# A change to a kernel

A Trainium2 kernel in Tile for eight cores. Each change is traced through the code before it is run; then its result is given, and at the end why.

## The inputs

From the reference program:

~~~python
kernel_name = 'mk_adj_preln_d1_adj_1024_567e30'
_drawn_inputs = setup_float32
def setup_float32(seed: int = 0):
    np.random.seed(seed)
    _w = jnp.asarray
    def _rec_inputs():
        import jax
        import jax.numpy as jnp
        _gk = jax.random.key(0)
        x = -0.0003929 + 0.9999 * jax.random.normal(jax.random.fold_in(_gk, 1), (32, 512, 1024), jnp.float32)
        _a = jax.random.bernoulli(jax.random.fold_in(_gk, 2), 0.0625, (512, 512))
        _a = jnp.logical_or(_a, jnp.swapaxes(_a, -1, -2))
        _a = jnp.logical_or(_a, jnp.eye(512, dtype=bool))
        _af = _a.astype(jnp.float32)
        _af = _af * jax.random.uniform(jax.random.fold_in(_gk, 3), (512, 512), jnp.float32, 0.05, 0.198159)
        adj = _af
        return x, adj
    x, adj = _rec_inputs()
    def _L0_gnn_setup():
        import jax, jax.numpy as jnp
        import numpy as np
        NEG_SLOPE = 0.01
        key = jax.random.key(0)
        k1, k2, k3, k4, k5 = jax.random.split(key, 5)
        B, C, N, O = (32, 512, 1024, 512)
        x = jax.random.normal(k1, (B, C, N), dtype=jnp.float32)
        wq = jax.random.normal(k2, (C,), dtype=jnp.float32) * (1.0 / np.sqrt(C))
        wk = jax.random.normal(k3, (C,), dtype=jnp.float32) * (1.0 / np.sqrt(C))
        wm = jax.random.normal(k4, (O, C), dtype=jnp.float32) * (1.0 / np.sqrt(C))
        bm = jax.random.normal(k5, (O,), dtype=jnp.float32) * 0.01
        return {'x': x, 'wq': wq, 'wk': wk, 'wm': wm, 'bm': bm}
    _L0_gnn_all = _L0_gnn_setup()
    _L0_gnn_in = {k: v for k, v in _L0_gnn_all.items() if k in ('wq', 'wk', 'bm', )}
    del _L0_gnn_all
    return {
        "x": x,
        "adj": adj,
        "L0_gnn_wq": _L0_gnn_in["wq"],
        "L0_gnn_wk": _L0_gnn_in["wk"],
        "L0_gnn_bm": _L0_gnn_in["bm"],
    }
def setup_float32(seed=0):
    import zlib
    import numpy as np
    out = dict(_drawn_inputs(seed))
    spreads = {}
    factors = {'L0_gnn_wq': 8.0, 'L0_gnn_wk': 8.0, 'L0_gnn_bm': 8.0}
    for name, (base, spread) in spreads.items():
        noise = np.random.default_rng([zlib.crc32(name.encode()), seed]).standard_normal(out[name].shape)
        drawn = base * np.exp(spread * noise) if base else spread * noise
        out[name] = jnp.asarray(drawn.astype(out[name].dtype))
    for name, factor in factors.items():
        out[name] = (out[name] * factor).astype(out[name].dtype)
    return out
def setup_inputs():
    return {k: jnp.asarray(v).astype(jnp.bfloat16) for k, v in setup_float32(0).items()}
~~~

## The kernel

This version passes the check below.

~~~python
import concourse.bass as bass
from concourse import mybir, masks
from concourse.libnrt import (TRN2_NUM_CORES_PER_NODE as NODE, PhysicalAddress,
    get_dma_mask_from_physical, logical_to_physical_core_id)
BF = mybir.dt.bfloat16
F32 = mybir.dt.float32
ET = mybir.EngineType
ALU = mybir.AluOpType
ACT = mybir.ActivationFunctionType
AX = mybir.AxisListType
NB = 4
SLOTS = 3
def input_shard_spec():
    return {"x": (("core_a", "core_b", "hbm"), None, None)}
def route(arm, src, dst):
    base = arm.logical - arm.logical % 8
    node4 = arm.node_id_4 & 1
    ps = logical_to_physical_core_id(base + src, node4, trn_type="TRN2")
    pd = logical_to_physical_core_id(base + dst, node4, trn_type="TRN2")
    pa = PhysicalAddress.from_phys(pd)
    return pa.rid, pa.pnc, get_dma_mask_from_physical(ps, pd)
class Rot:
    def __init__(self, tiles):
        self.t, self.i = tiles, 0
    def __call__(self):
        r = self.t[self.i % len(self.t)]
        self.i += 1
        return r
def kernel(tc, ins, outs):
    nc = tc.nc
    x, adj, out = ins["x"], ins["adj"], outs[0]
    wq, wk, bm = ins["L0_gnn_wq"], ins["L0_gnn_wk"], ins["L0_gnn_bm"]
    V, S, T = nc.vector, nc.scalar, nc.tensor
    with tc.sbuf_pool(name="sbuf", bufs=1) as pool, tc.psum_pool(name="ps", bufs=1) as pp, tc.manual_schedule(engines={ET.PE, ET.DVE, ET.Activation, ET.SP}):
        def sb(name, shape, dt=BF):
            return pool.tile(shape, dt, name=name)
        xt = [sb(f"xt{b}", [128, 4, 1024]) for b in range(NB)]
        adjn = sb("adjn", [128, 4, 512])
        wrow = sb("wrow", [12, 128])
        land = [[sb(f"land{s}_{k}", [128, 1024]) for k in range(SLOTS)] for s in range(1, 8)]
        for j in range(4):
            nc.sync.dma_start(out=xt[0][:, j, :], in_=x[0].rearrange("(j p) n -> p j n", p=128)[:, j, :])
        S.preload_act_table_set("natural_log_exp_and_others")
        for i, w in enumerate((wq, wk, bm)):
            nc.sync.dma_start(out=wrow[4 * i:4 * i + 4, :], in_=w.rearrange("(j p) -> j p", p=128))
        nc.sync.dma_start(out=adjn[:], in_=adj.rearrange("(j p) c -> p j c", p=128))
        for b in range(1, NB):
            nc.sync.dma_start(out=xt[b][:], in_=x[b].rearrange("(j p) n -> p j n", p=128))
        warm = sb("warm", [128, 512])
        V.memset(warm[:], 0.0)
        ident = sb("ident", [128, 128], F32)
        identb = sb("identb", [128, 128])
        sel = sb("sel", [128, 4, 128])
        selt = sb("selt", [128, 4], F32)
        ones = sb("ones", [1, 128], F32)
        comb = sb("comb", [128, 128])
        epst = sb("epst", [128, 1], F32)
        masks.make_identity(nc, ident[:])
        nc.gpsimd.memset(ones[:], 1.0)
        nc.gpsimd.memset(comb[:], 1.0 / 32)
        nc.gpsimd.memset(epst[:], 1e-5)
        V.tensor_copy(out=identb[:], in_=ident[:])
        def consts():
            for jj in range(4):
                V.tensor_reduce(out=selt[:, jj:jj + 1], in_=ident[:, jj:jj + 109:36], axis=AX.X, op=ALU.add)
            V.tensor_copy(out=sel[:], in_=selt[:, :, None].broadcast_to([128, 4, 128]))
        P = [pp.tile([128, 512], F32, name=f"bank{i}") for i in range(8)]
        rot = Rot(P)
        adjT = sb("adjT", [128, 4, 512])
        wT = sb("wT", [128, 12], F32)
        def prep(j):
            p = P[4 + j]
            for oo in range(4):
                T.matmul(p[:, 128 * oo:128 * oo + 128], adjn[:, oo, 128 * j:128 * j + 128], identb[:], start=True, stop=True)
        def prep_sc(j, act):
            d = D[0]
            if act:
                S.activation(out=d["adjs"][:, j, :], in_=P[4 + j][:], func=ACT.Copy, scale=d["rs"][:, j:j + 1])
            else:
                V.tensor_scalar(out=d["adjs"][:, j, :], in0=P[4 + j][:], scalar1=d["rs"][:, j:j + 1], scalar2=None, op0=ALU.mult)
        def prep_ev(j, act):
            if act:
                S.activation(out=adjT[:, j, :], in_=P[4 + j][:], func=ACT.Copy)
            else:
                V.tensor_copy(out=adjT[:, j, :], in_=P[4 + j][:])
        def prep_w():
            T.matmul(P[3][:, 0:12], wrow[:], identb[0:12, 0:12], start=True, stop=True)
            V.tensor_copy(out=wT[:], in_=P[3][:, 0:12])
        D = []
        for par in range(2):
            D.append(dict(
                h=sb(f"h{par}", [128, 4, 1024]), adjs=sb(f"adjs{par}", [128, 4, 512]),
                ws=sb(f"ws{par}", [128, 4, 2]), GT=sb(f"GT{par}", [128, 8, 512]),
                E=sb(f"E{par}", [128, 8, 1024]), st=sb(f"st{par}", [128, 4, 2, 6], F32),
                mv=sb(f"mv{par}", [128, 4, 2], F32), rs=sb(f"rs{par}", [128, 4], F32),
                qk=sb(f"qk{par}", [128, 8, 2], F32), qm=sb(f"qm{par}", [128, 4], F32),
                nk=sb(f"nk{par}", [128, 8], F32), d=sb(f"d{par}", [128, 8], F32),
                t=sb(f"t{par}", [128, 16], F32), r=sb(f"r{par}", [128, 8], F32),
                cw=sb(f"cw{par}", [128, 8, 32]), cf=sb(f"cf{par}", [128, 8], F32),
                nm=sb(f"nm{par}", [128, 1], F32),
                uvx=sb(f"uvx{par}", [128, 4, 32]), uvT=sb(f"uvT{par}", [128, 128]),
                u=sb(f"u{par}", [128, 1024]), v=sb(f"v{par}", [128, 1024]),
            ))
            nc.gpsimd.memset(D[par]["uvx"][:], 0.0)
        zs = sb("zs", [128, 1024])
        rz = sb("rz", [128, 1024], F32)
        tmp = Rot([sb(f"tmp{i}", [128, 1024]) for i in range(3)])
        ru = Rot([sb(f"ru{i}", [128, 1024]) for i in range(4)])
        def stat(b, j):
            d, X = D[b % 2], xt[b]
            for k in range(2):
                V.bn_stats(out=d["st"][:, j, k, :], in_=X[:, j, 512 * k:512 * k + 512])
            V.bn_aggr(out=d["mv"][:, j, :], in_=d["st"][:, j, :, :])
        def statk(b, j):
            d, X = D[b % 2], xt[b]
            for k in range(2):
                V.bn_stats(out=d["st"][:, j, k, :], in_=X[:, j, 512 * k:512 * k + 512])
        def aggr(b, j):
            d = D[b % 2]
            V.bn_aggr(out=d["mv"][:, j, :], in_=d["st"][:, j, :, :])
        def stat_act(b, j):
            d, X, w = D[b % 2], xt[b], tmp()
            S.activation(out=w[:], in_=X[:, j, :], func=ACT.Identity, scale=1.0 / 1024, accum_out=d["mv"][:, j, 0:1])
            S.activation(out=d["nm"][:], in_=d["mv"][:, j, 0:1], func=ACT.Copy, scale=-1.0 / 32)
            S.activation(out=w[:], in_=X[:, j, :], func=ACT.Square, scale=1.0 / 32, bias=d["nm"][:, 0:1], accum_out=d["mv"][:, j, 1:2])
        def hprime(b, j):
            d, X = D[b % 2], xt[b]
            V.tensor_scalar(out=d["h"][:, j, :], in0=X[:, j, :], scalar1=d["mv"][:, j, 0:1], scalar2=0.0, op0=ALU.subtract, op1=ALU.max)
        def rstd(b):
            d = D[b % 2]
            S.activation(out=d["rs"][:], in_=d["mv"][:, :, 1], func=ACT.Ln, bias=epst[:, 0:1])
            S.activation(out=d["rs"][:], in_=d["rs"][:], func=ACT.Exp, scale=-0.5)
        def scale_w(b):
            d = D[b % 2]
            V.tensor_tensor(out=d["ws"][:], in0=wT[:, 0:8].rearrange("p (i j) -> p j i", i=2), in1=d["rs"][:, :, None].broadcast_to([128, 4, 2]), op=ALU.mult)
        def scale_adj(b):
            d = D[b % 2]
            for j in range(4):
                V.tensor_scalar(out=d["adjs"][:, j, :], in0=adjT[:, j, :], scalar1=d["rs"][:, j:j + 1], scalar2=None, op0=ALU.mult)
        def qk(b, p):
            d = D[b % 2]
            for nj in range(8):
                for j in range(4):
                    T.matmul(p[:, 2 * nj:2 * nj + 2], d["h"][:, j, 128 * nj:128 * nj + 128], d["ws"][:, j, :], start=(j == 0), stop=(j == 3))
            V.tensor_reduce(out=d["qm"][:, 0:1], in_=p[:, 0:16:2], axis=AX.X, op=ALU.max)
            V.tensor_copy(out=d["qk"][:], in_=p[:, 0:16].rearrange("p (n i) -> p n i", i=2))
            V.tensor_scalar(out=d["nk"][:], in0=d["qk"][:, :, 1], scalar1=-1.0, scalar2=None, op0=ALU.mult)
        def qmax(b, p):
            d = D[b % 2]
            T.matmul(p[:, 128:256], d["qm"][:, 0:1].broadcast_to([128, 128]), ident[:], start=True, stop=True)
        def uv(b, p):
            d = D[b % 2]
            V.tensor_reduce(out=d["qm"][:, 1:2], in_=p[:, 128:256], axis=AX.X, op=ALU.max)
            V.tensor_scalar(out=d["t"][:, 0:8], in0=d["qk"][:, :, 1], scalar1=d["qm"][:, 1:2], scalar2=0.0, op0=ALU.add, op1=ALU.min)
            V.tensor_scalar(out=d["t"][:, 8:16], in0=d["nk"][:], scalar1=d["qm"][:, 1:2], scalar2=0.0, op0=ALU.subtract, op1=ALU.min)
            S.activation(out=d["uvx"][:, :, 0:16], in_=d["t"][:, None, :].broadcast_to([128, 4, 16]), func=ACT.Exp, scale=0.99)
            V.tensor_scalar(out=d["d"][:], in0=d["qk"][:, :, 0], scalar1=d["qm"][:, 1:2], scalar2=None, op0=ALU.subtract)
            S.activation(out=d["r"][:], in_=d["d"][:], func=ACT.Exp, scale=0.99)
            S.activation(out=d["cw"][:], in_=d["d"][:, :, None].broadcast_to([128, 8, 32]), func=ACT.Exp, scale=0.01)
        def cfc(b):
            d = D[b % 2]
            V.tensor_copy(out=d["cf"][:], in_=d["cw"][:, :, 0])
        def uvT(b, p=None):
            d = D[b % 2]
            p = p or rot()
            T.matmul(p[:, 256:384], d["uvx"][:].rearrange("p g k -> p (g k)"), identb[:], start=True, stop=True)
            V.tensor_copy(out=d["uvT"][:], in_=p[:, 256:384])
            cfc(b)
        def bcast(b, ps=None):
            d = D[b % 2]
            ps = ps or [rot() for _ in range(4)]
            for jj in range(4):
                for g in range(4):
                    T.matmul(ps[g][:, 128 * jj:128 * jj + 128], sel[32 * g:32 * g + 32, jj, :], d["uvT"][32 * g:32 * g + 32, :], start=True, stop=True, tile_position=(32 * g, 0))
            for g in range(4):
                w = d["u" if g < 2 else "v"][:, 512 * (g % 2):512 * (g % 2) + 512]
                if g == 2 or (g == 3 and b == 0):
                    V.tensor_copy(out=w, in_=ps[g][:])
                else:
                    S.activation(out=w, in_=ps[g][:], func=ACT.Copy)
        RU = {}
        def eact(b, j):
            d = D[b % 2]
            RU[b, j] = w = ru()
            S.activation(out=w[:], in_=d["u"][:], func=ACT.Copy, scale=d["r"][:, j:j + 1])
        def E(b, j):
            d = D[b % 2]
            if j % 2:
                if (b, j) not in RU:
                    eact(b, j)
                V.tensor_tensor(out=d["E"][:, j, :], in0=RU[b, j][:], in1=d["v"][:], op=ALU.max)
            else:
                V.scalar_tensor_tensor(out=d["E"][:, j, :], in0=d["u"][:], scalar=d["r"][:, j:j + 1], in1=d["v"][:], op0=ALU.mult, op1=ALU.max)
        def Gm(b, nj, p):
            d = D[b % 2]
            for j in range(4):
                T.matmul(p[:], d["h"][:, j, 128 * nj:128 * nj + 128], d["adjs"][:, j, :], start=(j == 0), stop=(j == 3))
        def Ge(b, nj, p):
            d = D[b % 2]
            S.activation(out=d["GT"][:, nj, :], in_=p[:], func=ACT.Copy, scale=d["cf"][:, nj:nj + 1])
        def Go(b, o, ps):
            d = D[b % 2]
            for hf in range(2):
                p = ps[hf]
                for q in range(4):
                    nj = 4 * hf + q
                    for j in range(4):
                        T.matmul(p[:, 128 * q:128 * q + 128], d["h"][:, j, 128 * nj:128 * nj + 128], d["adjs"][:, j, 128 * o:128 * o + 128], start=(j == 0), stop=(j == 3))
                for q in range(4):
                    nj = 4 * hf + q
                    S.activation(out=d["GT"][:, nj, 128 * o:128 * o + 128], in_=p[:, 128 * q:128 * q + 128], func=ACT.Copy, scale=d["cf"][:, nj:nj + 1])
        def Z(b, ps=None):
            d = D[b % 2]
            ps = ps or [rot(), rot()]
            for j in range(8):
                g = j % 4
                for k in range(2):
                    T.matmul(ps[k][32 * g:32 * g + 32, :], d["cw"][:, j, :], d["E"][:, j, 512 * k:512 * k + 512], start=(j < 4), stop=(j >= 4), tile_position=(0, 32 * g))
            for k in range(2):
                S.activation(out=zs[:, 512 * k:512 * k + 512], in_=ps[k][:], func=ACT.Copy)
        def Zc(b, ps=None):
            ps = ps or [rot(), rot()]
            for k in range(2):
                T.matmul(ps[k][:], comb[:], zs[:, 512 * k:512 * k + 512], start=True, stop=True)
                S.activation(out=rz[:, 512 * k:512 * k + 512], in_=ps[k][:], func=ACT.Ln)
            S.activation(out=rz[:], in_=rz[:], func=ACT.Exp, scale=-1.0)
        def oc(b, o, ps, js, ks=(0, 1)):
            d = D[b % 2]
            for j in js:
                for k in ks:
                    T.matmul(ps[k][:], d["GT"][:, j, 128 * o:128 * o + 128], d["E"][:, j, 512 * k:512 * k + 512], start=(j == 0), stop=(j == 7))
        pend = {}
        def ocm(b, o, ps, ks=(0, 1)):
            if (b, o) not in pend:
                pend[b, o] = tmp()
            w = pend[b, o]
            for k in ks:
                cs = slice(512 * k, 512 * k + 512)
                V.tensor_tensor(out=w[:, cs], in0=ps[k][:], in1=rz[:, cs], op=ALU.mult)
        def ocr(b, o):
            w = pend[b, o]
            S.activation(out=w[:], in_=w[:], func=ACT.Relu, bias=wT[:, 8 + o:9 + o])
        def oca(b, o):
            V.tensor_tensor(out=xt[b][:, o, :], in0=pend[b, o][:], in1=xt[b][:, o, :], op=ALU.add)
        def och(b, o, ps, k):
            cs = slice(512 * k, 512 * k + 512)
            w = tmp()
            V.tensor_tensor(out=w[:, 0:512], in0=ps[k][:], in1=rz[:, cs], op=ALU.mult)
            S.activation(out=w[:, 0:512], in_=w[:, 0:512], func=ACT.Relu, bias=wT[:, 8 + o:9 + o])
            V.tensor_tensor(out=xt[b][:, o, cs], in0=w[:, 0:512], in1=xt[b][:, o, cs], op=ALU.add)
        def heat(n, p):
            for i in range(n):
                T.matmul(p[:], warm[:, 0:128], warm[:], start=True, stop=True)
        R = range
        heat(10, P[0])
        statk(0, 0)
        statk(0, 1)
        stat_act(0, 2)
        aggr(0, 0)
        statk(0, 3)
        aggr(0, 1)
        aggr(0, 3)
        prep_w()
        for j in R(4):
            prep(j)
        rstd(0)
        for j in R(4):
            hprime(0, j)
            if j == 1:
                scale_w(0)
        for j in R(4):
            prep_sc(j, j >= 2)
        heat(3, P[0])
        qk(0, P[3])
        consts()
        heat(2, P[0])
        qmax(0, P[3])
        for j in R(4):
            prep_ev(j, True)
        uv(0, P[3])
        Gm(0, 0, P[0])
        heat(2, P[1])
        uvT(0, P[3])
        Ge(0, 0, P[0])
        heat(2, P[1])
        bcast(0, P[4:8])
        Gm(0, 1, P[1])
        Gm(0, 2, P[2])
        Ge(0, 1, P[1])
        eact(0, 1)
        E(0, 0)
        Gm(0, 3, P[0])
        Gm(0, 4, P[1])
        Ge(0, 2, P[2])
        eact(0, 3)
        E(0, 1)
        E(0, 2)
        Ge(0, 3, P[0])
        Gm(0, 5, P[2])
        Ge(0, 4, P[1])
        eact(0, 5)
        E(0, 3)
        E(0, 4)
        def mm(b, o, ps, i):
            d = D[b % 2]
            j, k = i // 2, i % 2
            T.matmul(ps[k][:], d["GT"][:, j, 128 * o:128 * o + 128], d["E"][:, j, 512 * k:512 * k + 512], start=(j == 0), stop=(j == 7))
        CH = [22, 17, 12]
        p0, p1, zz, c2 = P[4:6], P[6:8], P[0:2], P[2:4]
        prev, ne = None, 0
        def stats(n, mid=None):
            if n == 1:
                stat_act(n, 3)
            statk(n, 0)
            statk(n, 1)
            aggr(n, 0)
            if mid:
                mid()
            statk(n, 2)
            hprime(n, 0)
            aggr(n, 1)
            if n > 1:
                statk(n, 3)
            aggr(n, 2)
            if n > 1:
                aggr(n, 3)
            hprime(n, 1)
            hprime(n, 2)
            hprime(n, 3)
        for b in R(NB - 1):
            n = b + 1
            if b > 0:
                gb = [p0[0], p0[1], c2[1], zz[0], zz[1], c2[0], p0[0], p0[1]]
                for j in R(8):
                    Gm(b, j, gb[j])
                    Ge(b, j, gb[j])
                    if j == 0:
                        ocm(b - 1, 3, prev)
                    if j == 3:
                        ocr(b - 1, 3)
                    if ne < 8:
                        E(b, ne)
                        ne += 1
                p0, zz, c2 = [c2[1], zz[0]], [zz[1], c2[0]], [p0[0], p0[1]]
                Z(b, zz)
                stats(n, lambda: oca(b - 1, 3))
            tiny, p2, p3 = zz[0], [zz[1], c2[0]], p1
            sels = [p0[0], p0[1], c2[1], zz[0]]
            c = CH[b]
            hooks = {}
            def at(i, f, *args):
                hooks.setdefault(i, []).append((f, args))
            if b == 0:
                def g6():
                    Gm(0, 6, P[0])
                    Ge(0, 5, P[2])
                    eact(0, 7)
                    E(0, 5)
                def g7():
                    Gm(0, 7, P[1])
                    Ge(0, 6, P[0])
                    Ge(0, 7, P[1])
                    E(0, 6)
                    E(0, 7)
                at(4, g6)
                at(8, g7)
                at(8, stats, n)
                at(14, Z, b, zz)
                at(19, rstd, n)
                at(19, scale_w, n)
                at(21, Zc, b, c2)
                m0_, m1_ = 32, 37
            else:
                if b == 2:
                    at(4, rstd, n)
                at(5, Zc, b, c2)
                if b == 1:
                    at(6, rstd, n)
                at(6, scale_w, n)
                m0_, m1_ = (16, 32) if b == 1 else (17, 32)
            at(m0_, ocm, b, 0, p0)
            at(m0_ + 3, ocr, b, 0)
            at(m0_ + 6, oca, b, 0)
            at(m1_, ocm, b, 1, p1)
            at(m1_ + 3, ocr, b, 1)
            at(m1_ + 6, oca, b, 1)
            at(48, ocm, b, 2, p2)
            at(51, ocr, b, 2)
            at(55, oca, b, 2)
            at(c, qk, n, tiny)
            at(c + 4, qmax, n, tiny)
            at(c + 4, uv, n, tiny)
            at(c + 10, uvT, n, tiny)
            at(c + 10, scale_adj, n)
            sl = max(c + 14, m0_ + 6)
            at(sl, bcast, n, sels)
            at(sl, eact, n, 1)
            at(sl + 6, eact, n, 3)
            at(sl + 10, eact, n, 5)
            t = sl + 3
            ne = 0
            while t < 62 and ne < 8:
                at(t, E, n, ne)
                t += (5 if ne % 2 == 0 else 2)
                ne += 1
            for i in R(64):
                for f, args in hooks.get(i, []):
                    f(*args)
                if b == 0 and i < 32:
                    mm(b, (i // 2) % 2, (p0, p1)[(i // 2) % 2], 2 * (i // 4) + i % 2)
                else:
                    mm(b, i // 16, (p0, p1, p2, p3)[i // 16], i % 16)
            prev = p3
        b = NB - 1
        f = [p0[0], p0[1], c2[1], zz[0], zz[1], c2[0]]
        Go(b, 0, f[0:2])
        ocm(b - 1, 3, prev)
        while ne < 8:
            E(b, ne)
            ne += 1
        ocr(b - 1, 3)
        oca(b - 1, 3)
        ps = [f[2:4], f[4:6], prev, f[2:4]]
        Z(b, f[4:6])
        oc(b, 0, ps[0], R(8), [0])
        Zc(b, prev)
        oc(b, 0, ps[0], R(8), [1])
        for o in R(1, 4):
            Go(b, o, f[0:2])
            och(b, o - 1, ps[o - 1], 0)
            och(b, o - 1, ps[o - 1], 1)
            oc(b, o, ps[o], R(8), [0])
            oc(b, o, ps[o], R(8), [1])
        och(b, 3, ps[3], 0)
        och(b, 3, ps[3], 1)
        order = [(b, o) for b in range(NB) for o in range(4)]
        so = [l[:] for ls in land for l in ls]
        pieces = []
        for i, (b, o) in enumerate(order):
            if i < 15:
                pieces.append((i, b, o, slice(0, 1024), 0))
            else:
                pieces.append((i, b, o, slice(0, 512), 0))
                pieces.append((i, b, o, slice(512, 1024), 1))
        NS = 7 * SLOTS
        with tc.collective(replica_groups=[list(range(8))], shared_outs=so, sems=8 * SLOTS + 7) as cc:
            def rsem(s, i, h):
                return cc.sems[NS + SLOTS + s - 1] if h else cc.sems[(s - 1) * SLOTS + i % SLOTS]
            credit = cc.sems[NS:NS + SLOTS]
            for arm in tc.SwitchCoreId([ET.Pool, ET.SP], n=NODE):
                me = arm.logical % 8
                if me == 0:
                    cc.wait_entry_barrier(synchronizes=[so[0]])
                    for i, b, o, cs, h in pieces:
                        nc.sync.dma_start(out=out[b, 128 * o:128 * o + 128, cs], in_=xt[b][:, o, cs])
                        for s in range(1, 8):
                            l = land[s - 1][i % SLOTS]
                            n = bin(route(arm, s, 0)[2]).count("1")
                            cc.wait_inc(rsem(s, i, h), n, acquire=[l[:, cs]])
                            nc.sync.dma_start(out=out[s * 4 + b, 128 * o:128 * o + 128, cs], in_=l[:, cs])
                            if i + SLOTS < 16:
                                rid, pnc, mask = route(arm, 0, s)
                                mask = mask & -mask
                                cc.remote_sem_update(credit[i % SLOTS], pid=pnc, routing_id=rid, dma_engine_mask=mask, release=[l[:]])
                else:
                    rid, pnc, mask = route(arm, me, 0)
                    for i, b, o, cs, h in pieces:
                        l = land[me - 1][i % SLOTS]
                        if i >= SLOTS and not h:
                            cc.wait_inc(credit[i % SLOTS], 1, acquire_for_writing=[l[:]], block_collective=True)
                        cc.remote_dma(l[:, cs], xt[b][:, o, cs], remote_sem=rsem(me, i, h), pid=pnc, routing_id=rid, dma_engine_mask=mask)
~~~

## The check

Each version is built for the chip and then run in the instruction-level simulator with its race detector on. The run must end, and the outputs must be finite and agree with the reference within bounds. A version can fail by a data race, a semaphore race, a deadlock, NaN or inf, wrong values, a read of memory that it has not written, or a refusal by the build. The simulator fills memory that was never written with NaN and refuses most reads of bytes that still belong to an earlier tile. Tile gives a tile its slot at its first write; tiles of one tag take their slots in the order in which the code first writes them, while other ready work may be reordered; a deadlock over slots is found when the kernel is built.

## Change 1, to the kernel above

~~~diff
--- before.py
+++ after.py
@@ -246,7 +246,7 @@
             cs = slice(512 * k, 512 * k + 512)
             w = tmp()
             V.tensor_tensor(out=w[:, 0:512], in0=ps[k][:], in1=rz[:, cs], op=ALU.mult)
-            S.activation(out=w[:, 0:512], in_=w[:, 0:512], func=ACT.Relu, bias=wT[:, 8 + o:9 + o])
+            V.tensor_scalar(out=w[:, 0:512], in0=w[:, 0:512], scalar1=wT[:, 8 + o:9 + o], scalar2=0.0, op0=ALU.add, op1=ALU.max)
             V.tensor_tensor(out=xt[b][:, o, cs], in0=w[:, 0:512], in1=xt[b][:, o, cs], op=ALU.add)
         def heat(n, p):
             for i in range(n):
@@ -422,30 +422,36 @@
         oca(b - 1, 3)
         ps = [f[2:4], f[4:6], prev, f[2:4]]
         Z(b, f[4:6])
-        oc(b, 0, ps[0], R(8), [0])
-        Zc(b, prev)
+        oc(b, 0, ps[0], R(5), [0])
+        for k in R(2):
+            ks = slice(512 * k, 512 * k + 512)
+            T.matmul(prev[k][:], comb[:], zs[:, ks], start=True, stop=True)
+            S.activation(out=rz[:, ks], in_=prev[k][:], func=ACT.Ln)
+            S.activation(out=rz[:, ks], in_=rz[:, ks], func=ACT.Exp, scale=-1.0)
+        oc(b, 0, ps[0], R(5, 8), [0])
+        och(b, 0, ps[0], 0)
         oc(b, 0, ps[0], R(8), [1])
+        och(b, 0, ps[0], 1)
         for o in R(1, 4):
             Go(b, o, f[0:2])
-            och(b, o - 1, ps[o - 1], 0)
-            och(b, o - 1, ps[o - 1], 1)
             oc(b, o, ps[o], R(8), [0])
+            och(b, o, ps[o], 0)
             oc(b, o, ps[o], R(8), [1])
-        och(b, 3, ps[3], 0)
-        och(b, 3, ps[3], 1)
+            och(b, o, ps[o], 1)
         order = [(b, o) for b in range(NB) for o in range(4)]
         so = [l[:] for ls in land for l in ls]
         pieces = []
+        HALF = [12, 15]
         for i, (b, o) in enumerate(order):
-            if i < 15:
+            if i not in HALF:
                 pieces.append((i, b, o, slice(0, 1024), 0))
             else:
                 pieces.append((i, b, o, slice(0, 512), 0))
                 pieces.append((i, b, o, slice(512, 1024), 1))
         NS = 7 * SLOTS
-        with tc.collective(replica_groups=[list(range(8))], shared_outs=so, sems=8 * SLOTS + 7) as cc:
+        with tc.collective(replica_groups=[list(range(8))], shared_outs=so, sems=8 * SLOTS + 7 * len(HALF)) as cc:
             def rsem(s, i, h):
-                return cc.sems[NS + SLOTS + s - 1] if h else cc.sems[(s - 1) * SLOTS + i % SLOTS]
+                return cc.sems[NS + SLOTS + 7 * HALF.index(i) + s - 1] if h else cc.sems[(s - 1) * SLOTS + i % SLOTS]
             credit = cc.sems[NS:NS + SLOTS]
             for arm in tc.SwitchCoreId([ET.Pool, ET.SP], n=NODE):
                 me = arm.logical % 8
~~~

### Trace

1. The hunks in order.
 - `och`: the ScalarE Relu on `w[:, 0:512]` becomes a VectorE `tensor_scalar` (add the bias from `wT`, then max with 0).
 - Tail, image b = 3: the first `oc(b, 0, ...)` is split into j 0..4 and j 5..7 on `ps[0][0]`. `Zc` is inlined per half, on banks `prev[0]` and `prev[1]`, into `rz`. Each `och` now follows the matmuls that fill its half bank.
 - `HALF = [12, 15]`: items 12 and 15 are both cut into two pieces, where before only 15 was.
 - `sems=8 * SLOTS + 7 * len(HALF)` is 24 + 14 = 38, where it was 31. `rsem` with h = 1 indexes by `HALF.index(i)`.
 - The credit lines, `if i + SLOTS < 16:` and `if i >= SLOTS and not h:`, are not edited.

2. `och` operands. `w` is bf16 in SBUF, and `wT[:, 8 + o:9 + o]` is a [128, 1] fp32 slice written by `prep_w`. The Trainium skill's VectorE page allows a [P, 1] scalar at its own dtype. The second scalar is an immediate 0.0. add then max equals Relu(w + bias), so the value is the same up to bf16 rounding. The input and output are the same addresses exactly, not shifted, so the two halves of a 2-port mode do not cross. The VectorE neighbours form a chain on `w`; there is a read after write, and Tile's tracking puts the wait there. This hunk closes.

3. Does the split accumulation in `ps[0][0]` survive? `oc(b, 0, ps[0], R(5), [0])` issues j = 0 with start, then j = 1..4. Then two matmuls with start=True go to `prev[0]` and `prev[1]`, and j = 5..7 follow with stop at 7. With `f = [p0[0], p0[1], c2[1], zz[0], zz[1], c2[0]]`, `ps[0]` is `f[2:4]`, `prev` is the pair P[6:8] (p3 = p1), and `f` holds the other six banks. A start in another bank clears nothing in `f[2]`. `prev` was last read by `ocm(b - 1, 3, prev)`, issued earlier on VectorE, so the PE write follows that read by the tracked dependency.

4. `rz`: the last old readers are `ocm(2, 3)` on VectorE, both halves, issued before the tail's Ln. Each half gets Ln then Exp with scale -1, which gives 1/z, and only then `och(b, 0, ps[0], 0)` reads half 0. Half 1 is written before `och(b, 0, ps[0], 1)`. `zs` is filled by `Z(b, f[4:6])` beforehand. All writers come first.

5. Banks over o = 0..3. For o = 0 the outputs go to f[2], f[3]; for o = 1 to f[4], f[5], whose last use was Z, evacuated into `zs`; for o = 2 to `prev`, whose last reader is Ln; for o = 3 to f[2], f[3], whose last readers are the VectorE multiplies of `och(b, 0, ...)`. `Go` uses f[0], f[1] with its ScalarE evacuations each time. While VectorE reads `ps[o][0]` the PE fills `ps[o][1]`, another bank. No wait cycle appears: each engine's order follows PE, then ScalarE, then VectorE. `tmp()` rotates over 3 tiles, and a reuse waits on the `oca`/`och` add that read it. The compute tail closes.

6. Receive semaphores. For i = 12, h = 1 the index is 21 + 3 + 0 + s - 1, which is 24..30; for i = 15, h = 1 it is 31..37. The last is inside 38. The h = 0 pieces keep `(s - 1) * 3 + i % 3`, which is slot 0 for both 12 and 15. The piece (12, 1) has its own semaphore with one wait of n. These do not overlap.

7. Now the credits, with slot 0 run by hand for one sender s. Slot 0 carries items 0, 3, 6, 9, 12, 15. The sender waits for 1 on `credit[0]` at i = 3, 6, 9, 12 and, because of `not h`, once at i = 15. That is five waits.
 Core 0 sends a credit after each piece with i + 3 < 16. At i = 0, 3, 6, 9 that is one each. At i = 12, 15 < 16 holds, and `pieces` now contains (12, h = 0) and (12, h = 1). The test names no h, so both passes reach
 `cc.remote_sem_update(credit[i % SLOTS], ..., release=[l[:]])`.
 That is six increments against five waits. In the earlier code the only cut item was 15, where 18 < 16 is false, so no half piece ever released a slot.

8. Which increment does the wait at 15 take? The fifth, after (12, 0), is enough for `cc.wait_inc(credit[i % SLOTS], 1, acquire_for_writing=[l[:]], ...)`. At that point core 0 has acquired only `l[:, 0:512]` of item 12 and read only that half. The sixth, after (12, 1), is raised on the same semaphore with no wait of its own. Is there anything that orders the sixth with the sender's wait at 15? The sender sends (12, 0), (12, 1), 13, 14 and then waits; none of these waits on core 0's handling of (12, 1). Slots 1 and 2 credits at 13 and 14 come from items 10 and 11, earlier. So the sixth may land before the wait or after it, and the wait can be met with either increment present. That is a semaphore race on `credit[0]`, for each of the seven senders.

9. The data side of the same fault. After the fifth credit the sender may issue (15, 0) and then (15, 1), the latter into `l[:, 512:1024]`. Core 0's store for (12, 1), `nc.sync.dma_start(out=out[...], in_=l[:, cs])`, reads those bytes, and only the sixth credit follows it. Nothing orders that read with the write. In time the item-15 data are computed far later than item 12, so the simulated bytes would probably be right, and wrong values are unlikely. Only an ordering check sees it. No wait starves either, since there is a surplus of increments, so there is no deadlock.

10. Do core 0's other waits hide this? At (15, 0) core 0 waits on `rsem(s, 15, 0)`, after its own (12, 1) work in program order, but that orders core 0 after the sender, not the sender after core 0's read. It does not close the gap.

11. Weighing. The tail's arithmetic, banks and new semaphore indices hold. The cut of item 12 doubles its credit: six increments for five waits on `credit[0]`, and the release of a slot half of which is still unread. The unordered increment is met at the wait for item 15, before the unordered write of (15, 1) into `land`; the data race is the second candidate. The builder's own accounting of releases is not among the printed lines. The forecast is a semaphore race first.

Verdict before the run: it fails with a semaphore race (chance of passing: 5 in 100).

### Result

The version failed with a data race.

~~~text
concourse.bass_interp.WorkerRaceCondition: Worker process crashed during simulation: 1 (exit code 1)
Worker 1 raised bass_rust.RaceCondition: Multi-core race on land1_0_108: prior op issued by core 1, current op issued by core 1 (detected on core 0)
WRITE(land1_0_108) without proper synchronization with prior op WRITE(land1_0_108) that updates collective_24_88 to 16, but this WRITE only waited on collective_24_88 >= 0.
Prior Instruction I-1892 :  PL RemoteDMAHostgenTriggerAnt wait:S[DVE_88]>=199 out=[dt.bfloat16@land1_0_108_set+512:[[1024, 128], [1, 512]]] in=[dt.bfloat16@xt3_105_set+512:[[4096, 128], [1, 512]]] local_sem_update=SyncUpdate(sync_type='semaphore', id=153, ant_name='DMAHOSTGEN2_88', update_mode='sem-add-imm', update_value=16, update_reg=None) dma_engine_masks=[65535] alu_ops=[0] n_srcs=[1] n_dsts=[1] dst_core_ids=[4] dst_routing_ids=[0] dst_write_sems=[125] dst_write_sem_names=['collective_24_88'] src_core_ids=[256] src_read_sems=[256] src_read_sem_names=['']  layer=timed_kernel
Current Instruction I-1899 :  PL RemoteDMAHostgenTriggerAnt wait:S[DVE_88]>=217 out=[dt.bfloat16@land1_0_108_set+512:[[1024, 128], [1, 512]]] in=[dt.bfloat16@xt3_105_set+3584:[[4096, 128], [1, 512]]] local_sem_update=SyncUpdate(sync_type='semaphore', id=153, ant_name='DMAHOSTGEN2_88', update_mode='sem-add-imm', update_value=16, update_reg=None) dma_engine_masks=[65535] alu_ops=[0] n_srcs=[1] n_dsts=[1] dst_core_ids=[4] dst_routing_ids=[0] dst_write_sems=[132] dst_write_sem_names=['collective_31_88'] src_core_ids=[256] src_read_sems=[256] src_read_sem_names=['']  layer=timed_kernel
Prior Instruction Traceback:
File "kernel.py", line 477, in kernel
cc.remote_dma(l[:, cs], xt[b][:, o, cs], remote_sem=rsem(me, i, h), pid=pnc, routing_id=rid, dma_engine_mask=mask)
~~~

## Trying a fix

Steps 7 to 9 found it: the early credit. On `land1_0`, the prior write is sender 1's (12, 1), at xt3+512 with `collective_24`; the current one is (15, 1), at xt3+3584 with `collective_31`. The repair grants one credit per item, after its last piece.

~~~diff
--- before.py
+++ after.py
@@ -465,5 +465,5 @@
                             cc.wait_inc(rsem(s, i, h), n, acquire=[l[:, cs]])
                             nc.sync.dma_start(out=out[s * 4 + b, 128 * o:128 * o + 128, cs], in_=l[:, cs])
-                            if i + SLOTS < 16:
+                            if i + SLOTS < 16 and cs.stop == 1024:
                                 rid, pnc, mask = route(arm, 0, s)
                                 mask = mask & -mask
~~~

Whole items and second halves end at 1024, so slot 0 sends four credits, after items 0, 3, 6 and 9, and a fifth after (12, 1), against five waits. The release of `l[:]` follows both half stores, which waited for both arrivals, so item 15 is ordered behind them. Slots 1 and 2 keep their counts. The remaining risk is a fault in the recut compute tail hidden by the early stop; steps 2 to 5 hold. Chance of passing: 90 in 100.

The patched version passed the check.

The run confirms that one credit per item, after its last piece, cures the fault with five credits for five waits; the patched version was not run on a chip. Both cuts, the new semaphores and the reworked tail stay, though no run tested those hunks alone. It adds no needless order for a credit that frees the whole slot. Sending (15, 0) as soon as the first half is free would need separate credits for the halves.

## Why change 1 failed

The deciding rule, from the code and the message, is that a credit may free only bytes whose arrival was waited for and whose reads are done. The `cc.wait_inc` for (12, 0) has only `l[:, 0:512]` in `acquire=`, so it covers that half, and `release=[l[:]]` cannot stand for a second half whose wait core 0 declares only in the next piece. Before the change only item 15 was cut, and as 18 < 16 is false no half piece ever sent a credit.

On a chip it is not the checker alone that objects, though no run shows it: core 0's SP, issuing in order, can stand at another sender's (12, 0) while core 1, already credited, writes (15, 1) over the unread half, and the store would then copy item 15 into item 12's rows.

The trace in hindsight. Steps 7 to 9 reached the lines: a credit after (12, 0), and (15, 1) landing in the same half. Step 11 ranked them wrongly, placing "a semaphore race first" and the data race second. Step 8 had already said that the fifth increment "is enough" for the wait at 15. So the write after that wait is unprotected even if the sixth is never sent; that made the data race the firmer finding.

Step 9 named only core 0's store as the earlier access. It missed the sender's own earlier write of (12, 1), whose `rsem(s, 12, 1)` nothing has to wait for before the fifth credit leaves. Its "wrong values are unlikely" assumed that the cores keep pace; the loop `for s in range(1, 8)` shows that one late sender delays every store behind it.

Whether the surplus sixth increment would be reported by itself was not run. For the wait at 15 it would be harmless if it were ordered after that wait or after the fifth; step 8 looked only at the wait. The patched version sends no sixth.

To carry over. When an item of a credited slot is cut into pieces, check that each credit frees only pieces that have been waited for and read, so that one credit for the whole slot comes after the last piece, and that credits still equal the sender's waits. If the early credit already admits an overwrite, rank that data race above the surplus increment.
